# A change to a kernel

A Trainium2 kernel in raw Bass. Each change is traced through the code before it is run; then its result is given, and at the end why.

## The inputs

From the reference program:

~~~python
kernel_name = 'mk_cond_resid_d2_seqx_r2_fb6e60'
~~~

The reference program's inputs, by name, type and shape:

~~~text
x: float32 [8, 512, 512]
cond_1024: float32 [8, 512]
L0_cond_Wx: float32 [512, 2048]
L0_cond_Wh: float32 [512, 2048]
L0_cond_b: float32 [2048]
L1_cond_conv_b: float32 [512]
L1_cond_Wp: float32 [512, 128]
L1_cond_bp: float32 [128]
L1_cond_Ws: float32 [512, 64]
L1_cond_bs: float32 [64]
L1_cond_A_log: float32 [64]
L1_cond_dt_log: float32 [64]
L1_cond_Wo: float32 [64, 512]
L1_cond_bo: float32 [512]
~~~

## The kernel

This version passes the check below. Parts that the changes do not touch are left out, as marked.

~~~python
import concourse.bass as bass
from concourse import mybir
from contextlib import ExitStack
def lstm_ssm_kernel(nc: bass.Bass, x, cond, Wx, Wh, b, conv_b, Wp, bp, Ws, bs, A_log, dt_log, Wo, bo, out):
    f32 = mybir.dt.float32
    f32r = mybir.dt.float32r
    f16 = mybir.dt.float16
    bf16 = mybir.dt.bfloat16
    i32 = mybir.dt.int32
    ALU = mybir.AluOpType
    ACT = mybir.ActivationFunctionType
    NB, T, D, H, G, N = 8, 512, 512, 512, 4, 64
    KC = D // 128
    TB = 32
    NBLK = T // TB
    COLS = NB * TB
    TAPS = 8
    HALO = (TAPS - 1) * NB
    ROW = HALO + COLS
    TT = TB // 2
    NG = T // TT
    SC = 4096.0
    XR = 4
    HS = 4
    SERIES = 7
    ctx = ExitStack()
    with ctx:
        def sb(name, shape, dt=f32):
            return ctx.enter_context(nc.sbuf_tensor(name, shape, dt))
        def bank(name):
            return ctx.enter_context(nc.psum_tensor(name, [128, 512], f32))
        def sem(name):
            return ctx.enter_context(nc.semaphore(name))
# ... lines 34 to 38 left out
        xh = sb("xh", [128, 2, KC, 128], f32r)
        xl = sb("xl", [128, 2, KC, 128], f32r)
        xs = sb("xs", [128, KC, 512])
        seed = sb("seed", [128, 2, TT // 2, 2, 256])
        mask = sb("mask", [128, 2])
        yt = sb("yt", [128, XR, KC, ROW])
        h32 = sb("h32", [128, KC, HS, NB])
# ... lines 46 to 48 left out
        cvot = sb("cvot", [128, 2048])
        xn = sb("xn", [128, 2, D])
        wp = sb("wp", [128, KC, 2 * N])
        ws = sb("ws", [128, KC, N])
        woa = sb("woa", [N + 1, D])
        vec = sb("vec", [52, 128])
        vecT = sb("vecT", [128, 52])
        sml = sb("sml", [5, N])
        smT = sb("smT", [N, 5])
        smC = sb("smC", [128, 2])
# ... lines 59 to 61 left out
        top = sb("top", [128, 8])
# ... lines 63 to 79 left out
        dec = sb("dec", [N, TB])
        dtv = sb("dtv", [N, 2])
        decay = sb("decay", [N, 1])
        cv = cvot[:, 0:KC * COLS].rearrange("p (c n) -> p c n", c=KC)
        ot = cvot[:, KC * COLS:2048].rearrange("p (i d) -> p i d", i=2)
        scratch = nc.dram_tensor("xw_rows", [2, KC, 128, 512], f32, kind="Internal").ap()
        rec = [bank("recA"), bank("recB")]
# ... lines 87 to 89 left out
        pbc = bank("pbc")
# ... lines 91 to 93 left out
        s_late = sem("s_late")
        s_wx = [sem(f"s_wx{g}") for g in range(G)]
        s_wh = [sem(f"s_wh{k}") for k in range(KC)]
        s_bias = sem("s_bias")
        s_rows = [sem(f"s_rows{c}") for c in range(KC)]
        s_seedin = sem("s_seedin")
        s_out = [sem(f"s_out{i}") for i in range(2)]
        s_zero, s_ident = sem("s_zero"), sem("s_ident")
        s_os = [sem(f"s_os{q}") for q in range(2)]
        s_h32 = [sem(f"s_h32{q}") for q in range(2)]
        s_rec = [sem(f"s_rec{q}") for q in range(2)]
        s_xtr, s_xmm = sem("s_xtr"), sem("s_xmm")
        s_umm, s_bcmm, s_omm = sem("s_umm"), sem("s_bcmm"), sem("s_omm")
        s_vt, s_st, s_bits, s_top = sem("s_vt"), sem("s_st"), sem("s_bits"), sem("s_top")
        s_tr = [sem(f"s_tr{q}") for q in range(2)]
        s_add = [sem(f"s_add{q}") for q in range(2)]
# ... lines 110 to 112 left out
        s_h = [sem(f"s_h{q}") for q in range(2)]
        s_max, s_scale, s_wlo, s_first, s_bl, s_hz, s_mask = (
            sem(n) for n in ("s_max", "s_scale", "s_wlo", "s_first", "s_bl", "s_hz", "s_mask"))
        s_yadd, s_halo, s_conv = sem("s_yadd"), sem("s_halo"), sem("s_conv")
        s_wxh, s_wxl, s_xlow = sem("s_wxh"), sem("s_wxl"), sem("s_xlow")
        s_vecT, s_smT, s_ones, s_dec = (sem(n) for n in ("s_vecT", "s_smT", "s_ones", "s_dec"))
        s_den, s_rcp, s_w, s_w2, s_ser, s_sp = (sem(n) for n in ("s_den", "s_rcp", "s_w", "s_w2", "s_ser", "s_sp"))
# ... lines 120 to 122 left out
        s_seed = [sem(f"s_seed{q}") for q in range(2)]
        s_whi = sem("s_whi")
        s_xev, s_wev, s_oev = sem("s_xev"), sem("s_wev"), sem("s_oev")
        s_abs, s_pos, s_ssig, s_ct, s_usb = (sem(n) for n in ("s_abs", "s_pos", "s_ssig", "s_ct", "s_usb"))
        convb_col = lambda c: vecT[:, 16 + c:17 + c]
        cond_col = lambda k, c: vecT[:, 20 + 4 * k + c:21 + 4 * k + c]
        wxv = Wx.rearrange("(k p) (g c n) -> p k g c n", p=128, g=G, c=KC)
        whv = Wh.rearrange("(k p) n -> p k n", p=128)
        wxm = [[w[:, :, :].rearrange("p k (g c j u) -> p k c j g u", g=G, c=KC, j=4) for w in (wxh, wxl)]][0]
        bm = bhl[:, :].rearrange("p (g c j u) -> p c j g u", g=G, c=KC, j=4)
        wst = seed[:, :, :, :, :].rearrange("p s t q f -> p (s t q f)").rearrange("p (k n) -> p k n", k=KC)
        def steps_of(a, m, i):
            return a[:, TB * m + TT * i:TB * m + TT * i + TT, :]
        def stage(c):
            flat = cvot[:, :] if c % 2 else yt[:, 2:4, :, :].rearrange("p m k r -> p (m k r)")[:, 0:KC * H]
            return flat.rearrange("p (k g n) -> p k g n", k=KC, g=G)
        def due(t, first, rate, count):
            return range(max(0, (t - first) * rate), min(count, (t - first + 1) * rate))
        LAST = NBLK - 2
        pieces = [(n, 0, TB) for n in range(NBLK - 1)] + [(NBLK - 1, a, e) for a, e in ((0, 16), (16, 32))]
        NP = len(pieces)
        pieces_of = {n: [i for i, p in enumerate(pieces) if p[0] == n] for n in range(NBLK)}
        MANY = (5, 7, 12)
        EARLY = 8
        def span(i):
            n, a, e = pieces[i]
            return n, a, e, NB * (e - a)
        def parts_of(i):
            n, a, e, cols = span(i)
            down = list(range(TAPS - 1, -1, -1))
            return [(a, e, down)] if i < NP - 1 else [(a, e - 2 * HS, down), (e - 2 * HS, e, down[::-1])]
        def conv_order(i):
            groups = ((0, 1), (2, 3)) if i < LAST else (range(KC),)
            order = [(part, c, z) for part in range(len(parts_of(i))) for cs in groups for z in range(TAPS) for c in cs]
            if i == NP - 1:
                late = [(1, c, z) for cs in ((0, 1), (2, 3)) for z in range(TAPS // 2, TAPS) for c in cs]
                order[-len(late):] = late
            return order
        conv_count = {}
        for i in range(NP):
            for part, c, z in conv_order(i):
                conv_count[i, c, part, z] = len(conv_count) + 1
        def rcp_parts(key):
            return 1 if key < 2 or span(key - 2)[3] <= COLS // 2 else 4
        rcp_count = [sum(rcp_parts(f) for f in range(key + 1)) for key in range(NP + 2)]
        def soft_order(key):
            return ["abs", "pos", "sig"], ["den"] + ["rcp"] * rcp_parts(key) + ["w", "w2", "top"] + ["term"] * SERIES + ["sum"]
        def post_order(i):
            on_act, on_dve = soft_order(i + 2)
            return ["u"] + on_act + ["c"] + on_dve + ["drive"] + ["scan"] * NB + ["ys"]
        par_order = sum(soft_order(0), []) + ["dtv"] + sum(soft_order(1), []) + ["dtv", "decay"]
        PAR = (6, 3)
        conv_when, post_when, u_when, bc_when, out_when = {}, {}, {}, {}, {}
        begin = T - TB - 1
        for i, (n, a, e) in enumerate(pieces):
            if i < LAST:
                base = TB * n + TB
                conv_when[i] = [(0, KC * TAPS, base + 1, 2)]
                u_when[i] = [base + 10 + k for k in range(KC)]
                bc_when[i] = [base + z for z in (14, 15, 17, 18)]
                post_when[i] = (base + 19, 2)
                out_when[n, 0] = (base + 36, base + 37, base + 38)
                out_when[n, 1] = (base + 39, base + 41, base + 42)
                continue
            many = MANY[i - LAST]
            slot = max(begin + 1, TB * n + e)
            jobs = len(conv_order(i))
            conv_when[i] = []
            rest = 0
            if i == NP - 1:
                slot = max(begin + 1, T - 2 * HS)
                conv_when[i].append((0, KC * TAPS, slot, EARLY))
                slot = max(slot + KC * TAPS // 8, T - HS)
                conv_when[i].append((KC * TAPS, 3 * KC * TAPS // 2, slot, EARLY))
                slot = max(slot + 2, T)
                rest = 3 * KC * TAPS // 2
            u_when[i] = [slot + 1] * KC
            conv_when[i].append((rest, jobs, slot, many))
            slot += (jobs - rest - 1) // many + 1
            gap = (2, 1, 0)[i - LAST]
            bc_when[i] = [slot + gap * k // 2 for k in range(KC)]
            begin = slot + 3 * gap // 2 + 1
            post_when[i] = (begin, many)
            slot = begin + (len(post_order(i)) - 1) // many + 2
            if i == LAST:
# ... lines 208 to 212 left out
        END = slot + 1
        def x_base(g):
            return TT * (g - 2) + 1
        def ev_when(g):
            return x_base(g) + KC - 1
        load_of = [0] * (END + 1)
        for i in range(NP):
            if i < LAST:
                for k in range(KC):
                    load_of[u_when[i][k]] += 2
                    load_of[bc_when[i][k]] += 2
        for (n, i), when in out_when.items():
            load_of[when[0]] += 2
            load_of[when[1]] += 2
# ... lines 227 to 240 left out
        def tiles_done(t):
            return sum(1 for j in range(quota[t][1]) if project[j][1:] == (KC - 1, 3))
        block = ctx.enter_context(nc.Block())
        @block.sync
        def _(sync):
            def load_x(g):
                if g >= 2:
                    sync.wait_ge(s_xtr, g - 1)
                sync.dma_start(xn[:, g % 2, :], steps_of(x, g // 2, g % 2)).then_inc(s_xn[g % 2], 16)
            def rows_out(g, c):
                sync.wait_ge(s_wev, KC * g + c + 1)
                sync.dma_start(scratch[g % 2, c, :, :], xs[:, c, :]).then_inc(s_rows[c], 16)
            def rows_back(g, c):
                if c == 0 and g >= 2:
                    sync.wait_ge(s_seed[1], TT * (g - 1))
                if c == 0 and g == 0:
                    sync.wait_ge(s_whi, KC)
                    sync.wait_ge(s_wlo, KC)
                sync.wait_ge(s_rows[c], 16 * (g + 1))
                back = scratch[g % 2, c, :, :].rearrange("(t q) (j f) -> j q t f", q=2 * NB, j=4)
                for j in range(4):
                    sync.dma_start(seed[32 * j:32 * j + 2 * NB, g % 2, :, c // 2, 128 * (c % 2):128 * (c % 2) + 128],
                                   back[j]).then_inc(s_seedin, 16)
            load_x(0)
            load_x(1)
            sync.dma_start(vec[0:16, :], b.rearrange("(r p) -> r p", p=128)).then_inc(s_par, 16)
# ... lines 267 to 273 left out
                sync.dma_start(xs[z:z + 1, :, :].rearrange("p c n -> p (c n)"),
                               b.rearrange("(a n) -> a n", a=1)).then_inc(s_bias, 16)
            for k in range(KC):
                sync.dma_start(wst[:, k, :], whv[:, k, :]).then_inc(s_wh[k], 16)
            for c in range(KC):
                if c >= 2:
                    sync.wait_ge(s_wxl, c - 1)
                for k in range(KC):
                    sync.dma_start(stage(c)[:, k, :, :], wxv[:, k, :, c, :]).then_inc(s_wx[c], 16)
            for c in range(KC):
                rows_out(0, c)
                if c:
                    rows_back(0, c - 1)
            rows_back(0, KC - 1)
            sync.dma_start(wp[:, :, :], Wp.rearrange("(k p) n -> p k n", p=128)).then_inc(s_late, 16)
            sync.dma_start(ws[:, :, :], Ws.rearrange("(k p) n -> p k n", p=128)).then_inc(s_late, 16)
            sync.dma_start(woa[0:N, :], Wo).then_inc(s_late, 16)
            sync.dma_start(woa[N:N + 1, :], bo.rearrange("(a n) -> a n", a=1)).then_inc(s_late, 16)
            sync.dma_start(smC[N:2 * N, 0:1], bp[N:2 * N].rearrange("(p a) -> p a", a=1)).then_inc(s_late, 16)
            sync.dma_start(smC[N:2 * N, 1:2], bs.rearrange("(p a) -> p a", a=1)).then_inc(s_late, 16)
            load_x(2)
            load_x(3)
            for t in range(END):
                if t % TT == TT // 2 and 4 <= t // TT + 3 < NG:
                    load_x(t // TT + 3)
                if t < T - TT:
                    for c in range(tiles_done(t - 1) if t % TT else 0, tiles_done(t)):
                        rows_out(t // TT + 1, c)
                        rows_back(t // TT + 1, c)
                for n in range(NBLK):
                    for i in range(2):
                        if out_when[n, i][2] == t:
# ... lines 306 to 311 left out
        def _(pool):
            pool.memset(ident[:, :], 0.0).then_inc(s_zero, 1)
            pool.wait_ge(s_zero, 1)
            pool.affine_select(out=ident[:, :], in_=ident[:, :], compare_op=ALU.not_equal, fill=1.0, base=0,
                               pattern=[[-1, 128]], channel_multiplier=1).then_inc(s_ident, 1)
            for t in range(T):
                pool.wait_ge(s_tg[0], t + 1)
                pool.tensor_scalar(osc[0][:, :], act[0][:, 2, :], 1.0, SC, ALU.add, ALU.mult).then_inc(s_os[0], 1)
                for q in range(2):
                    pool.wait_ge(s_tc[q], t + 1)
                    pool.wait_ge(s_os[q], t + 1)
                    if t % HS == 0 and t and q == 0:
                        pool.wait_ge(s_yadd, t // HS)
                    pool.tensor_tensor(h32[:, 2 * q:2 * q + 2, t % HS, :],
                                       osc[q][:, :].rearrange("p (c b) -> p c b", c=2),
                                       tc[q][:, :].rearrange("p (c b) -> p c b", c=2), ALU.mult).then_inc(s_h32[q], 1)
        @block.tensor
        def _(pe):
# ... lines 330 to 352 left out
            def recur(t, half, k):
                if half == 0 and k % 2 == 0:
                    pe.wait_ge(s_h[k // 2], t + 1)
                if k == 0:
                    pe.wait_ge(s_seed[half], t + 1)
                for h in (h0b if t == 0 else [hb[(t - 1) % 2]]):
                    for w in (whi, wlo):
                        for j in range(4):
                            ins = pe.matmul(rec[half][32 * j:32 * j + 2 * NB, 0:256].rearrange("p (c f) -> p c f", c=2),
                                            h[:, k, :],
                                            w[:, k, :, :].rearrange("p (c j) f -> p c j f", j=4)[:, 2 * half:2 * half + 2, j, :],
                                            start=False, stop=(k == KC - 1), skip_group_check=True)
                if k == KC - 1:
                    ins.then_inc(s_rec[half], 1)
            def y_u(i, k):
                n, a, e, cols = span(i)
                if k == 0:
                    pe.wait_ge(s_yadd, (TB * n + e - 1) // HS + 1)
                    if i:
                        pe.wait_ge(s_usb, i)
                for z in range(2):
                    some = slice(z * cols // 2, z * cols // 2 + cols // 2)
                    src = yt[:, n % XR, k, HALO + NB * a:HALO + NB * e]
                    ins = pe.matmul(pu[N * z:N * z + N, some], ws[:, k, :], src[:, some],
                                    start=(k == 0), stop=(k == KC - 1))
                if k == KC - 1:
                    ins.then_inc(s_umm, 1)
            def y_bc(i, k):
                n, a, e, cols = span(i)
                if k == 0 and i:
                    pe.wait_ge(s_ct, i)
                pe.wait_ge(s_conv, max(conv_count[i, k, p, TAPS - 1] for p in range(len(parts_of(i)))))
                ins = pe.matmul(pbc[:, 0:cols], wp[:, k, :], cv[:, k, 0:cols], start=(k == 0), stop=(k == KC - 1))
                if k == KC - 1:
                    ins.then_inc(s_bcmm, 1)
            def o_residual(n, i, c):
                if c == 0:
                    pe.wait_ge(s_yadd, (TB * n + TT * i + TT - 1) // HS + 1)
                    if (n, i) != (0, 0):
                        pe.wait_ge(s_oev, 2 * n + i)
                pe.matmul(po[:, 128 * c:128 * c + 128], yt[:, n % XR, c, HALO + 128 * i:HALO + 128 * i + 128],
                          ident[:, :], start=(c == 0), stop=False, is_transpose=True)
# ... lines 395 to 402 left out
            def beside(t):
                for i in range(NP):
                    for k in range(KC):
                        if u_when[i][k] == t:
                            y_u(i, k)
                    for k in range(KC):
                        if bc_when[i][k] == t:
                            y_bc(i, k)
                for n in range(NBLK):
                    for i in range(2):
                        if out_when[n, i][0] == t:
                            for c in range(KC):
                                o_residual(n, i, c)
                        for z in range(2):
                            if out_when[n, i][1 + z] == t:
                                o_matmul(n, i, z)
                for g in range(2, NG):
                    for k in range(KC):
                        if x_base(g) + k == t:
                            x_transpose(g, k)
                for c, k, part in project[slice(*quota[t])]:
                    x_project(t // TT + 1, c, k, part)
# ... lines 425 to 441 left out
            for t in range(END):
# ... lines 443 to 448 left out
                    recur(t, 1, 1)
                    recur(t, 1, 2)
                    recur(t, 1, 3)
                if t == TB:
                    pe.wait_ge(s_late, 16 * 6)
                beside(t)
        @block.scalar
        def _(act_eng):
# ... lines 457 to 473 left out
            def x_rows(g, c):
# ... lines 475 to 481 left out
                act_eng.activation(dst[:, :, 0:3, :], src[:, :, 0:3, :], ACT.Copy, scale=scale[:, 2:3])
                act_eng.activation(dst[:, :, 3, :], src[:, :, 3, :], ACT.Copy, scale=scale[:, 3:4]).then_inc(s_wev, 1)
            def seeds(t, q):
                if t % TT == 0 and q == 0:
                    act_eng.wait_ge(s_seedin, 256 * (t // TT + 1))
                act_eng.activation(rec[q][:, 0:256], seed[:, t // TT % 2, t % TT // 2, q, :],
                                   ACT.Copy, scale=mask[:, t % 2:t % 2 + 1]).then_inc(s_seed[q], 1)
            def soft(key, name, src, bias, cols):
                if name == "abs":
                    act_eng.activation(av[:, 0:cols], src, ACT.Abs, bias=bias).then_inc(s_abs, 1)
                elif name == "pos":
                    act_eng.activation(sp[:, 0:cols], src, ACT.Relu, bias=bias).then_inc(s_pos, 1)
                elif name == "sig":
                    act_eng.wait_ge(s_abs, key + 1)
                    act_eng.activation(sg[:, 0:cols], av[:, 0:cols], ACT.Sigmoid, scale=-1.0).then_inc(s_ssig, 1)
            def post(i, name):
                n, a, e, cols = span(i)
                half = cols // 2
                if name == "u":
                    act_eng.wait_ge(s_umm, i + 1)
                    if i:
                        act_eng.wait_ge(s_scan, i)
                    else:
                        act_eng.wait_ge(s_dtv, 2)
                        act_eng.wait_ge(s_late, 16 * 6)
                    act_eng.activation(us[:, 0:half], pu[0:N, 0:half], ACT.Identity, bias=smT[:, 2:3])
                    act_eng.activation(us[:, half:cols], pu[N:2 * N, half:cols], ACT.Identity,
                                       bias=smC[N:2 * N, 1:2]).then_inc(s_usb, 1)
                elif name == "c":
                    if i:
                        act_eng.wait_ge(s_ys, i)
                    act_eng.activation(ct[:, 0:cols], pbc[N:2 * N, 0:cols], ACT.Tanh,
                                       bias=smC[N:2 * N, 0:1]).then_inc(s_ct, 1)
                else:
                    if name == "abs":
                        act_eng.wait_ge(s_bcmm, i + 1)
                    soft(i + 2, name, pbc[0:N, 0:cols], smT[:, 0:1], cols)
            def param(j):
                key = 0 if j < par_order.index("dtv") else 1
                col = (4, 3)[key]
                if par_order[j] == "abs":
                    if key:
                        act_eng.wait_ge(s_dtv, 1)
                    else:
                        act_eng.wait_ge(s_smT, 1)
                soft(key, par_order[j], smT[:, col:col + 1], 0.0, 1)
# ... lines 528 to 532 left out
            def beside(t):
                for i in range(NP):
                    order = post_order(i)
                    for j in due(t, *post_when[i], len(order)):
                        post(i, order[j])
                for j in due(t, *PAR, len(par_order)):
                    param(j)
                for n in range(NBLK):
                    for i in range(2):
                        if out_when[n, i][2] == t:
                            o_store(n, i)
                for g in range(2, NG):
                    for part in range(2):
                        if ev_when(g) + part == t:
                            x_evacuate(g, part)
                for c, k, part in project[slice(*quota[t])]:
                    if part == 3:
                        x_rows(t // TT + 1, c)
            def gates(t, q):
                act_eng.wait_ge(s_add[q], t + 1)
                act_eng.activation(act[q][:, 0:G, :].rearrange("p g n -> p (g n)"),
                                   pre[q][:, :, :, :].rearrange("p g c b -> p (g c b)"), ACT.Tanh, scale=gain).then_inc(s_tg[q], 1)
            def opened(t):
                act_eng.wait_ge(s_tg[1], t + 1)
                act_eng.activation(osc[1][:, :], act[1][:, 2, :], ACT.Copy, bias=SC, scale=SC).then_inc(s_os[1], 1)
            def tanh_c(t, q):
                act_eng.wait_ge(s_c[q], t + 2)
                act_eng.activation(tc[q][:, :], act[q][:, 4, :], ACT.Tanh, scale=0.5).then_inc(s_tc[q], 1)
# ... lines 561 to 565 left out
            act_eng.reg_load(gain, scale[0:1, 1:2].bitcast(i32))
            for k in range(KC):
                dst = whi[:, k, :, :].rearrange("p c (g u) -> p g c u", g=G)
                src = wst[:, k, :].rearrange("p (g c u) -> p g c u", g=G, u=32)
                act_eng.activation(dst[:, 0:3, :, :], src[:, 0:3, :, :], ACT.Copy, scale=scale[:, 0:1])
                act_eng.activation(dst[:, 3, :, :], src[:, 3, :, :], ACT.Copy, scale=top[:, 7:8]).then_inc(s_whi, 1)
            for c in range(KC):
                x_rows(0, c)
# ... lines 574 to 590 left out
        def _(dve):
            def x_low(g, part):
                m, i = g // 2, g % 2
                if part == 0:
                    dve.wait_ge(s_xev, g + 1)
                    if g >= 2:
                        dve.wait_ge(s_xmm, KC * (g - 1))
                ks = slice(2 * part, 2 * part + 2)
                ins = dve.tensor_tensor(xl[:, g % 2, ks, :], yt[:, m % XR, ks, HALO + 128 * i:HALO + 128 * i + 128],
                                        xh[:, g % 2, ks, :].bitcast(f32), ALU.subtract)
                if part:
                    ins.then_inc(s_xlow, 1)
# ... lines 603 to 610 left out
            def w_low(k):
                dve.wait_ge(s_whi, k + 1)
                for g in range(G):
                    ins = dve.scalar_tensor_tensor(
                        wlo[:, k, :, :].rearrange("p c (g u) -> p g c u", g=G)[:, g, :, :],
                        wst[:, k, :].rearrange("p (g c u) -> p g c u", g=G, u=32)[:, g, :, :],
                        top[:, 7:8] if g == 3 else scale[:, 0:1],
                        whi[:, k, :, :].rearrange("p c (g u) -> p g c u", g=G)[:, g, :, :], ALU.mult, ALU.subtract)
                ins.then_inc(s_wlo, 1)
            def open_(t, q):
                dve.wait_ge(s_rec[q], t + 1)
                dve.transpose(tr[q][:, :, :, :, :].rearrange("p c g z b -> p (c g z b)"),
                              rec[q][:, 0:256]).then_inc(s_tr[q], 1)
# ... lines 624 to 653 left out
            def y_halo(n):
                if n == 0:
                    dve.memset(yt[:, 0, :, 0:HALO], 0.0).then_inc(s_halo, 1)
                    return
                dve.wait_ge(s_yadd, TB * n // HS)
                dve.tensor_copy(yt[:, n % XR, :, 0:HALO], yt[:, (n - 1) % XR, :, COLS:ROW]).then_inc(s_halo, 1)
            def conv(i, part, c, z):
                n, a, e, cols = span(i)
                lo, hi, taps = parts_of(i)[part]
                k = taps[z]
                cvv = cv[:, c, NB * (lo - a):NB * (hi - a)]
                src = yt[:, n % XR, c, NB * (lo + k):NB * (hi + k)]
                last = hi - 1 + k - (TAPS - 1)
                if last >= 0 and (z == 0 or part):
                    dve.wait_ge(s_yadd, (TB * n + last) // HS + 1)
                if z == 0:
                    dve.wait_ge(s_halo, n + 1)
                    if i:
                        dve.wait_ge(s_bcmm, i)
                    dve.tensor_scalar(cvv, src, cond_col(k, c), convb_col(c), ALU.mult, ALU.add).then_inc(s_conv, 1)
                else:
                    dve.wait_ge(s_conv, conv_count[i, c, part, z - 1])
                    dve.scalar_tensor_tensor(cvv, src, cond_col(k, c), cvv, ALU.mult, ALU.add).then_inc(s_conv, 1)
            def soft(key, name, z, cols):
                S = lambda a: a[:, 0:cols]
                if name == "den":
                    dve.wait_ge(s_ssig, key + 1)
                    dve.tensor_scalar(S(av), S(sg), -1.0, 2.0, ALU.mult, ALU.add).then_inc(s_den, 1)
                elif name == "rcp":
                    some = slice(z * cols // rcp_parts(key), (z + 1) * cols // rcp_parts(key))
                    dve.wait_ge(s_den, key + 1)
                    dve.reciprocal(acc[:, some], av[:, some]).then_inc(s_rcp, 1)
                elif name == "w":
                    dve.wait_ge(s_rcp, rcp_count[key])
                    dve.tensor_tensor(S(sg), S(sg), S(acc), ALU.mult).then_inc(s_w, 1)
                elif name == "w2":
                    dve.wait_ge(s_w, key + 1)
                    dve.tensor_tensor(S(w2), S(sg), S(sg), ALU.mult).then_inc(s_w2, 1)
                elif name == "top":
                    dve.wait_ge(s_w2, key + 1)
                    dve.tensor_scalar(S(acc), S(w2), 1.0 / (2 * SERIES + 1), None, ALU.mult).then_inc(s_ser, 1)
                elif name == "term":
                    i = SERIES - 1 - z
                    dve.wait_ge(s_ser, (SERIES + 1) * key + 1 + z)
                    dve.scalar_tensor_tensor(S(acc), S(acc), 1.0 / (2 * i + 1), S(w2) if i else S(sg),
                                             ALU.add, ALU.mult).then_inc(s_ser, 1)
                elif name == "sum":
                    dve.wait_ge(s_ser, (SERIES + 1) * (key + 1))
                    dve.wait_ge(s_pos, key + 1)
                    dve.scalar_tensor_tensor(S(sp), S(acc), 2.0, S(sp), ALU.mult, ALU.add).then_inc(s_sp, 1)
            def post(i, name, z):
                n, a, e, cols = span(i)
                if name == "drive":
                    dve.wait_ge(s_sp, i + 3)
                    dve.wait_ge(s_usb, i + 1)
                    dve.scalar_tensor_tensor(sp[:, 0:cols], sp[:, 0:cols], dtv[:, 0:1], us[:, 0:cols],
                                             ALU.mult, ALU.mult).then_inc(s_drive, 1)
                elif name == "scan":
                    if z == 0:
                        dve.wait_ge(s_drive, i + 1)
                    init = 0.0
                    if i:
                        before = pieces[i - 1][2] - pieces[i - 1][1]
                        init = st[:, (i - 1) % 2, before - 1, z:z + 1]
                    ins = dve.tensor_tensor_scan(st[:, i % 2, 0:e - a, z], dec[:, 0:e - a], sp[:, z:cols:NB], init,
                                                 ALU.mult, ALU.add)
                    if z == NB - 1:
                        ins.then_inc(s_scan, 1)
                elif name == "ys":
                    dve.wait_ge(s_scan, i + 1)
                    dve.wait_ge(s_ct, i + 1)
                    if n >= 2:
                        dve.wait_ge(s_omm, 2 * (n - 2) + 2)
                    dve.tensor_tensor(ys[0:N, n % 2, NB * a:NB * e], ct[:, 0:cols],
                                      st[:, i % 2, 0:e - a, :].rearrange("p t b -> p (t b)"),
                                      ALU.mult).then_inc(s_ys, 1)
                else:
                    soft(i + 2, name, z, cols)
            def param(j):
                key = 0 if j <= par_order.index("dtv") else 1
                name = par_order[j]
                if name == "dtv":
                    dve.wait_ge(s_sp, key + 1)
                    dve.tensor_copy(dtv[:, key:key + 1], sp[:, 0:1]).then_inc(s_dtv, 1)
                elif name == "decay":
                    dve.wait_ge(s_dtv, 2)
                    dve.tensor_tensor(decay[:, :], dtv[:, 0:1], dtv[:, 1:2], ALU.mult).then_inc(s_dec, 1)
                    dve.wait_ge(s_dec, 2)
                    dve.tensor_scalar(decay[:, :], decay[:, :], -1.0, 1.0, ALU.mult, ALU.add).then_inc(s_dec, 1)
                    dve.wait_ge(s_dec, 3)
                    dve.tensor_scalar(dec[:, :], dec[:, :], decay[:, 0:1], None, ALU.mult).then_inc(s_dec, 1)
                else:
                    z = par_order[:j].count(name) - key * (SERIES if name == "term" else 1)
                    soft(key, name, z, 1)
            def beside(t):
                if (t + 1) % TB == 0 and t + 1 < T:
                    y_halo((t + 1) // TB)
                for i in range(NP):
                    order = conv_order(i)
                    for lo, hi, first, rate in conv_when[i]:
                        for j in due(t, first, rate, hi - lo):
                            conv(i, *order[lo + j])
                    order = post_order(i)
                    for j in due(t, *post_when[i], len(order)):
                        post(i, order[j], order[:j].count(order[j]))
                for g in range(2, NG):
                    for part in range(2):
                        if ev_when(g) + 2 + part == t:
                            x_low(g, part)
                for j in due(t, *PAR, len(par_order)):
                    param(j)
            dve.memset(ys[N:N + 1, :, :], 1.0).then_inc(s_ones, 1)
            dve.memset(dec[:, :], 1.0).then_inc(s_dec, 1)
            for q in range(2):
                dve.memset(act[q][:, 4, :], 0.0).then_inc(s_c[q], 1)
# ... lines 769 to 805 left out
                dve.sem_inc(s_h[q], 1)
            for k in range(KC):
                dve.wait_ge(s_wh[k], 16)
                dve.tensor_reduce(top[:, k:k + 1], wst[:, k, :], mybir.AxisListType.X, ALU.max,
                                  apply_absolute_value=True).then_inc(s_max, 1)
            dve.wait_ge(s_max, KC)
            dve.tensor_reduce(top[:, 4:5], top[:, 0:KC], mybir.AxisListType.X, ALU.max).then_inc(s_max, 1)
            dve.wait_ge(s_ident, 1)
            dve.wait_ge(s_max, KC + 1)
# ... lines 815 to 853 left out
_INS = ['x', 'cond_1024', 'L0_cond_Wx', 'L0_cond_Wh', 'L0_cond_b', 'L1_cond_conv_b', 'L1_cond_Wp', 'L1_cond_bp',
        'L1_cond_Ws', 'L1_cond_bs', 'L1_cond_A_log', 'L1_cond_dt_log', 'L1_cond_Wo', 'L1_cond_bo']
_OUTS = [((8, 512, 512), 'float32')]
def kernel(**inputs):
# ... lines 858 to 863 left out
    for name in _INS:
        a = _np.ascontiguousarray(inputs[name])
        arrays[f"in_{name}_dram"] = a
        args.append(nc.dram_tensor(f"in_{name}_dram", a.shape, _mybir.dt.from_np(a.dtype), kind="ExternalInput").ap())
    for i, (shape, dtype) in enumerate(_OUTS):
        dt = _mybir.dt.from_np(_np.dtype(dtype))
        args.append(nc.dram_tensor(f"out_{i}_dram", shape, dt, kind="ExternalOutput").ap())
# ... lines 871 to 875 left out
~~~

## The check

Each version is built for the chip and then run in the instruction-level simulator with its race detector on. The run must end, and the outputs must be finite and agree with the reference within bounds. A version can fail by a data race, a semaphore race, a deadlock, NaN or inf, wrong values, a read of memory that it has not written, or a refusal by the build. The simulator fills memory that was never written with NaN and refuses most reads of bytes that still belong to an earlier tile. The race detector takes semaphore waits and drains, with what follows from them, as order. Queue order serves between TensorE's matmuls and transposes, except in the row-tile case below; on another engine it does not order a compute instruction's write after an earlier compute instruction's read, whatever the distance. It also counts as data races, when nothing orders them, two engines on one PSUM bank and 32-partition quadrant, reads included; two matmuls from different row tiles of one tiling mode into one bank and quadrant; and two Pool instructions in which different Q7 cores both read or both write the same 16 partitions, the cores being counted from each operand's start partition. A wait on an engine's compute instruction covers its earlier compute instructions. Most reads of SBUF or PSUM bytes last written under another tensor's name are refused, padding included.

## Change 1, to the kernel above

~~~diff
--- before.py
+++ after.py
@@ -19,6 +19,7 @@
     ROW = HALO + COLS
     TT = TB // 2
     NG = T // TT
+    TS = 8
     SC = 4096.0
     XR = 4
     HS = 4
@@ -39,7 +40,7 @@
         xh = sb("xh", [128, 2, KC, 128], f32r)
         xl = sb("xl", [128, 2, KC, 128], f32r)
         xs = sb("xs", [128, KC, 512])
-        seed = sb("seed", [128, 2, TT // 2, 2, 256])
+        seed = sb("seed", [128, 2, TS // 2, 2, 256])
         mask = sb("mask", [128, 2])
         yt = sb("yt", [128, XR, KC, ROW])
         h32 = sb("h32", [128, KC, HS, NB])
@@ -49,6 +50,7 @@
         cvot = sb("cvot", [128, 2048])
         xn = sb("xn", [128, 2, D])
         wp = sb("wp", [128, KC, 2 * N])
+        wpk = sb("wpk", [128, TAPS, KC, 2 * N])
         ws = sb("ws", [128, KC, N])
         woa = sb("woa", [N + 1, D])
         vec = sb("vec", [52, 128])
@@ -80,7 +82,6 @@
         dec = sb("dec", [N, TB])
         dtv = sb("dtv", [N, 2])
         decay = sb("decay", [N, 1])
-        cv = cvot[:, 0:KC * COLS].rearrange("p (c n) -> p c n", c=KC)
         ot = cvot[:, KC * COLS:2048].rearrange("p (i d) -> p i d", i=2)
         scratch = nc.dram_tensor("xw_rows", [2, KC, 128, 512], f32, kind="Internal").ap()
         rec = [bank("recA"), bank("recB")]
@@ -96,14 +97,14 @@
         s_wh = [sem(f"s_wh{k}") for k in range(KC)]
         s_bias = sem("s_bias")
         s_rows = [sem(f"s_rows{c}") for c in range(KC)]
-        s_seedin = sem("s_seedin")
+        s_seedin = [sem(f"s_seedin{z}") for z in range(2)]
         s_out = [sem(f"s_out{i}") for i in range(2)]
         s_zero, s_ident = sem("s_zero"), sem("s_ident")
         s_os = [sem(f"s_os{q}") for q in range(2)]
         s_h32 = [sem(f"s_h32{q}") for q in range(2)]
         s_rec = [sem(f"s_rec{q}") for q in range(2)]
         s_xtr, s_xmm = sem("s_xtr"), sem("s_xmm")
-        s_umm, s_bcmm, s_omm = sem("s_umm"), sem("s_bcmm"), sem("s_omm")
+        s_umm, s_bcmm, s_omm, s_cbmm = sem("s_umm"), sem("s_bcmm"), sem("s_omm"), sem("s_cbmm")
         s_vt, s_st, s_bits, s_top = sem("s_vt"), sem("s_st"), sem("s_bits"), sem("s_top")
         s_tr = [sem(f"s_tr{q}") for q in range(2)]
         s_add = [sem(f"s_add{q}") for q in range(2)]
@@ -113,7 +114,7 @@
         s_h = [sem(f"s_h{q}") for q in range(2)]
         s_max, s_scale, s_wlo, s_first, s_bl, s_hz, s_mask = (
             sem(n) for n in ("s_max", "s_scale", "s_wlo", "s_first", "s_bl", "s_hz", "s_mask"))
-        s_yadd, s_halo, s_conv = sem("s_yadd"), sem("s_halo"), sem("s_conv")
+        s_yadd, s_halo, s_wpk, s_cb = sem("s_yadd"), sem("s_halo"), sem("s_wpk"), sem("s_cb")
         s_wxh, s_wxl, s_xlow = sem("s_wxh"), sem("s_wxl"), sem("s_xlow")
         s_vecT, s_smT, s_ones, s_dec = (sem(n) for n in ("s_vecT", "s_smT", "s_ones", "s_dec"))
         s_den, s_rcp, s_w, s_w2, s_ser, s_sp = (sem(n) for n in ("s_den", "s_rcp", "s_w", "s_w2", "s_ser", "s_sp"))
@@ -130,7 +131,8 @@
         whv = Wh.rearrange("(k p) n -> p k n", p=128)
         wxm = [[w[:, :, :].rearrange("p k (g c j u) -> p k c j g u", g=G, c=KC, j=4) for w in (wxh, wxl)]][0]
         bm = bhl[:, :].rearrange("p (g c j u) -> p c j g u", g=G, c=KC, j=4)
-        wst = seed[:, :, :, :, :].rearrange("p s t q f -> p (s t q f)").rearrange("p (k n) -> p k n", k=KC)
+        wst = [seed[:, k, :, :, :].rearrange("p t q f -> p (t q f)") if k < 2 else
+               wpk[:, 4 * k - 8:4 * k - 4, :, :].rearrange("p z c n -> p (z c n)") for k in range(KC)]
         def steps_of(a, m, i):
             return a[:, TB * m + TT * i:TB * m + TT * i + TT, :]
         def stage(c):
@@ -142,26 +144,18 @@
         pieces = [(n, 0, TB) for n in range(NBLK - 1)] + [(NBLK - 1, a, e) for a, e in ((0, 16), (16, 32))]
         NP = len(pieces)
         pieces_of = {n: [i for i, p in enumerate(pieces) if p[0] == n] for n in range(NBLK)}
-        MANY = (5, 7, 12)
+        MANY = (4, 6, 12)
         EARLY = 8
         def span(i):
             n, a, e = pieces[i]
             return n, a, e, NB * (e - a)
-        def parts_of(i):
+        def conv_order(i):
             n, a, e, cols = span(i)
-            down = list(range(TAPS - 1, -1, -1))
-            return [(a, e, down)] if i < NP - 1 else [(a, e - 2 * HS, down), (e - 2 * HS, e, down[::-1])]
-        def conv_order(i):
-            groups = ((0, 1), (2, 3)) if i < LAST else (range(KC),)
-            order = [(part, c, z) for part in range(len(parts_of(i))) for cs in groups for z in range(TAPS) for c in cs]
-            if i == NP - 1:
-                late = [(1, c, z) for cs in ((0, 1), (2, 3)) for z in range(TAPS // 2, TAPS) for c in cs]
-                order[-len(late):] = late
-            return order
-        conv_count = {}
-        for i in range(NP):
-            for part, c, z in conv_order(i):
-                conv_count[i, c, part, z] = len(conv_count) + 1
+            if i < NP - 1:
+                return [(c, k, a, e) for k in range(TAPS) for c in range(KC)]
+            reach = [min(e, e - HS + TAPS - 1 - k) for k in range(TAPS)]
+            return ([(c, k, a, reach[k]) for k in range(TAPS) for c in range(KC)] +
+                    [(c, k, reach[k], e) for k in range(TAPS) for c in range(KC) if reach[k] < e])
         def rcp_parts(key):
             return 1 if key < 2 or span(key - 2)[3] <= COLS // 2 else 4
         rcp_count = [sum(rcp_parts(f) for f in range(key + 1)) for key in range(NP + 2)]
@@ -172,36 +166,34 @@
             return ["u"] + on_act + ["c"] + on_dve + ["drive"] + ["scan"] * NB + ["ys"]
         par_order = sum(soft_order(0), []) + ["dtv"] + sum(soft_order(1), []) + ["dtv", "decay"]
         PAR = (6, 3)
-        conv_when, post_when, u_when, bc_when, out_when = {}, {}, {}, {}, {}
-        begin = T - TB - 1
+        WPK = (14, 2)
+        CB = 24
+        conv_when, post_when, u_when, out_when = {}, {}, {}, {}
+        begin = T - TB + 1
         for i, (n, a, e) in enumerate(pieces):
+            jobs = len(conv_order(i))
             if i < LAST:
                 base = TB * n + TB
-                conv_when[i] = [(0, KC * TAPS, base + 1, 2)]
+                slow = i < LAST - 2
+                conv_when[i] = [(0, 12, base + 5, 2), (12, jobs, base + 11, 1)] if slow else [(0, jobs, base + 5, 2)]
                 u_when[i] = [base + 10 + k for k in range(KC)]
-                bc_when[i] = [base + z for z in (14, 15, 17, 18)]
-                post_when[i] = (base + 19, 2)
-                out_when[n, 0] = (base + 36, base + 37, base + 38)
-                out_when[n, 1] = (base + 39, base + 41, base + 42)
+                slot = base + (31 if slow else 21)
+                post_when[i] = (slot, 2)
+                out_when[n, 0] = (slot + 17, slot + 18, slot + 19)
+                out_when[n, 1] = (slot + 20, slot + 22, slot + 23)
                 continue
             many = MANY[i - LAST]
             slot = max(begin + 1, TB * n + e)
-            jobs = len(conv_order(i))
-            conv_when[i] = []
-            rest = 0
             if i == NP - 1:
-                slot = max(begin + 1, T - 2 * HS)
-                conv_when[i].append((0, KC * TAPS, slot, EARLY))
-                slot = max(slot + KC * TAPS // 8, T - HS)
-                conv_when[i].append((KC * TAPS, 3 * KC * TAPS // 2, slot, EARLY))
-                slot = max(slot + 2, T)
-                rest = 3 * KC * TAPS // 2
-            u_when[i] = [slot + 1] * KC
-            conv_when[i].append((rest, jobs, slot, many))
-            slot += (jobs - rest - 1) // many + 1
-            gap = (2, 1, 0)[i - LAST]
-            bc_when[i] = [slot + gap * k // 2 for k in range(KC)]
-            begin = slot + 3 * gap // 2 + 1
+                conv_when[i] = [(0, KC * TAPS, T - HS, EARLY), (KC * TAPS, jobs, T, jobs)]
+                u_when[i] = [T] * KC
+                slot = T + 1
+            else:
+                rate = (3, 5)[i - LAST]
+                conv_when[i] = [(0, jobs, slot, rate)]
+                u_when[i] = [slot + 1] * KC
+                slot += (jobs - 1) // rate + 1
+            begin = slot
             post_when[i] = (begin, many)
             slot = begin + (len(post_order(i)) - 1) // many + 2
             if i == LAST:
@@ -220,7 +212,9 @@
             if i < LAST:
                 for k in range(KC):
                     load_of[u_when[i][k]] += 2
-                    load_of[bc_when[i][k]] += 2
+            for lo, hi, first, rate in conv_when[i]:
+                for j in range(lo, hi):
+                    load_of[first + (j - lo) // rate] += 2
         for (n, i), when in out_when.items():
             load_of[when[0]] += 2
             load_of[when[1]] += 2
@@ -249,18 +243,22 @@
                 sync.dma_start(xn[:, g % 2, :], steps_of(x, g // 2, g % 2)).then_inc(s_xn[g % 2], 16)
             def rows_out(g, c):
                 sync.wait_ge(s_wev, KC * g + c + 1)
+                if c == 0 and g >= 2:
+                    for z in range(2):
+                        sync.wait_ge(s_seedin[z], 256 * (g - 1))
                 sync.dma_start(scratch[g % 2, c, :, :], xs[:, c, :]).then_inc(s_rows[c], 16)
-            def rows_back(g, c):
-                if c == 0 and g >= 2:
-                    sync.wait_ge(s_seed[1], TT * (g - 1))
-                if c == 0 and g == 0:
-                    sync.wait_ge(s_whi, KC)
-                    sync.wait_ge(s_wlo, KC)
+            def rows_back(g, c, z):
+                if c == 0:
+                    if 2 * g + z >= 2:
+                        sync.wait_ge(s_seed[1], TS * (2 * g + z - 1))
+                    elif z == 0:
+                        sync.wait_ge(s_whi, KC)
+                        sync.wait_ge(s_wlo, KC)
                 sync.wait_ge(s_rows[c], 16 * (g + 1))
                 back = scratch[g % 2, c, :, :].rearrange("(t q) (j f) -> j q t f", q=2 * NB, j=4)
                 for j in range(4):
-                    sync.dma_start(seed[32 * j:32 * j + 2 * NB, g % 2, :, c // 2, 128 * (c % 2):128 * (c % 2) + 128],
-                                   back[j]).then_inc(s_seedin, 16)
+                    sync.dma_start(seed[32 * j:32 * j + 2 * NB, z, :, c // 2, 128 * (c % 2):128 * (c % 2) + 128],
+                                   back[j, :, TS // 2 * z:TS // 2 * z + TS // 2, :]).then_inc(s_seedin[z], 16)
             load_x(0)
             load_x(1)
             sync.dma_start(vec[0:16, :], b.rearrange("(r p) -> r p", p=128)).then_inc(s_par, 16)
@@ -274,7 +272,7 @@
                 sync.dma_start(xs[z:z + 1, :, :].rearrange("p c n -> p (c n)"),
                                b.rearrange("(a n) -> a n", a=1)).then_inc(s_bias, 16)
             for k in range(KC):
-                sync.dma_start(wst[:, k, :], whv[:, k, :]).then_inc(s_wh[k], 16)
+                sync.dma_start(wst[k], whv[:, k, :]).then_inc(s_wh[k], 16)
             for c in range(KC):
                 if c >= 2:
                     sync.wait_ge(s_wxl, c - 1)
@@ -283,8 +281,10 @@
             for c in range(KC):
                 rows_out(0, c)
                 if c:
-                    rows_back(0, c - 1)
-            rows_back(0, KC - 1)
+                    rows_back(0, c - 1, 0)
+            rows_back(0, KC - 1, 0)
+            for c in range(KC):
+                rows_back(0, c, 1)
             sync.dma_start(wp[:, :, :], Wp.rearrange("(k p) n -> p k n", p=128)).then_inc(s_late, 16)
             sync.dma_start(ws[:, :, :], Ws.rearrange("(k p) n -> p k n", p=128)).then_inc(s_late, 16)
             sync.dma_start(woa[0:N, :], Wo).then_inc(s_late, 16)
@@ -294,12 +294,15 @@
             load_x(2)
             load_x(3)
             for t in range(END):
+                if t % TT == 0 and TT <= t < T:
+                    for c in range(KC):
+                        rows_back(t // TT, c, 1)
                 if t % TT == TT // 2 and 4 <= t // TT + 3 < NG:
                     load_x(t // TT + 3)
                 if t < T - TT:
                     for c in range(tiles_done(t - 1) if t % TT else 0, tiles_done(t)):
                         rows_out(t // TT + 1, c)
-                        rows_back(t // TT + 1, c)
+                        rows_back(t // TT + 1, c, 0)
                 for n in range(NBLK):
                     for i in range(2):
                         if out_when[n, i][2] == t:
@@ -377,13 +380,30 @@
                                     start=(k == 0), stop=(k == KC - 1))
                 if k == KC - 1:
                     ins.then_inc(s_umm, 1)
-            def y_bc(i, k):
+            def conv_bias():
+                pe.wait_ge(s_late, 16 * 6)
+                pe.wait_ge(s_vecT, 1)
+                for c in range(KC):
+                    ins = pe.matmul(pbc[:, 0:1], wp[:, c, :], convb_col(c), start=(c == 0), stop=(c == KC - 1))
+                ins.then_inc(s_cbmm, 1)
+            def conv(i, j):
                 n, a, e, cols = span(i)
-                if k == 0 and i:
-                    pe.wait_ge(s_ct, i)
-                pe.wait_ge(s_conv, max(conv_count[i, k, p, TAPS - 1] for p in range(len(parts_of(i)))))
-                ins = pe.matmul(pbc[:, 0:cols], wp[:, k, :], cv[:, k, 0:cols], start=(k == 0), stop=(k == KC - 1))
-                if k == KC - 1:
+                order = conv_order(i)
+                c, k, lo, hi = order[j]
+                if j == 0:
+                    if i == 0:
+                        pe.wait_ge(s_cb, 2)
+                        pe.wait_ge(s_wpk, TAPS * KC)
+                    else:
+                        pe.wait_ge(s_ct, i)
+                    pe.wait_ge(s_halo, n + 1)
+                last = hi - 1 + k - (TAPS - 1)
+                if last >= 0:
+                    pe.wait_ge(s_yadd, (TB * n + last) // HS + 1)
+                ins = pe.matmul(pbc[:, NB * (lo - a):NB * (hi - a)], wpk[:, k, c, :],
+                                yt[:, n % XR, c, NB * (lo + k):NB * (hi + k)],
+                                start=(j == 0), stop=(j == len(order) - 1), skip_group_check=True)
+                if j == len(order) - 1:
                     ins.then_inc(s_bcmm, 1)
             def o_residual(n, i, c):
                 if c == 0:
@@ -405,9 +425,9 @@
                     for k in range(KC):
                         if u_when[i][k] == t:
                             y_u(i, k)
-                    for k in range(KC):
-                        if bc_when[i][k] == t:
-                            y_bc(i, k)
+                    for lo, hi, first, rate in conv_when[i]:
+                        for j in due(t, first, rate, hi - lo):
+                            conv(i, lo + j)
                 for n in range(NBLK):
                     for i in range(2):
                         if out_when[n, i][0] == t:
@@ -449,8 +469,8 @@
                     recur(t, 1, 1)
                     recur(t, 1, 2)
                     recur(t, 1, 3)
-                if t == TB:
-                    pe.wait_ge(s_late, 16 * 6)
+                if t == CB:
+                    conv_bias()
                 beside(t)
         @block.scalar
         def _(act_eng):
@@ -482,9 +502,9 @@
                 act_eng.activation(dst[:, :, 0:3, :], src[:, :, 0:3, :], ACT.Copy, scale=scale[:, 2:3])
                 act_eng.activation(dst[:, :, 3, :], src[:, :, 3, :], ACT.Copy, scale=scale[:, 3:4]).then_inc(s_wev, 1)
             def seeds(t, q):
-                if t % TT == 0 and q == 0:
-                    act_eng.wait_ge(s_seedin, 256 * (t // TT + 1))
-                act_eng.activation(rec[q][:, 0:256], seed[:, t // TT % 2, t % TT // 2, q, :],
+                if t % TS == 0 and q == 0:
+                    act_eng.wait_ge(s_seedin[t // TS % 2], 256 * (t // TT + 1))
+                act_eng.activation(rec[q][:, 0:256], seed[:, t // TS % 2, t % TS // 2, q, :],
                                    ACT.Copy, scale=mask[:, t % 2:t % 2 + 1]).then_inc(s_seed[q], 1)
             def soft(key, name, src, bias, cols):
                 if name == "abs":
@@ -566,7 +586,7 @@
             act_eng.reg_load(gain, scale[0:1, 1:2].bitcast(i32))
             for k in range(KC):
                 dst = whi[:, k, :, :].rearrange("p c (g u) -> p g c u", g=G)
-                src = wst[:, k, :].rearrange("p (g c u) -> p g c u", g=G, u=32)
+                src = wst[k].rearrange("p (g c u) -> p g c u", g=G, u=32)
                 act_eng.activation(dst[:, 0:3, :, :], src[:, 0:3, :, :], ACT.Copy, scale=scale[:, 0:1])
                 act_eng.activation(dst[:, 3, :, :], src[:, 3, :, :], ACT.Copy, scale=top[:, 7:8]).then_inc(s_whi, 1)
             for c in range(KC):
@@ -613,7 +633,7 @@
                 for g in range(G):
                     ins = dve.scalar_tensor_tensor(
                         wlo[:, k, :, :].rearrange("p c (g u) -> p g c u", g=G)[:, g, :, :],
-                        wst[:, k, :].rearrange("p (g c u) -> p g c u", g=G, u=32)[:, g, :, :],
+                        wst[k].rearrange("p (g c u) -> p g c u", g=G, u=32)[:, g, :, :],
                         top[:, 7:8] if g == 3 else scale[:, 0:1],
                         whi[:, k, :, :].rearrange("p c (g u) -> p g c u", g=G)[:, g, :, :], ALU.mult, ALU.subtract)
                 ins.then_inc(s_wlo, 1)
@@ -657,23 +677,15 @@
                     return
                 dve.wait_ge(s_yadd, TB * n // HS)
                 dve.tensor_copy(yt[:, n % XR, :, 0:HALO], yt[:, (n - 1) % XR, :, COLS:ROW]).then_inc(s_halo, 1)
-            def conv(i, part, c, z):
-                n, a, e, cols = span(i)
-                lo, hi, taps = parts_of(i)[part]
-                k = taps[z]
-                cvv = cv[:, c, NB * (lo - a):NB * (hi - a)]
-                src = yt[:, n % XR, c, NB * (lo + k):NB * (hi + k)]
-                last = hi - 1 + k - (TAPS - 1)
-                if last >= 0 and (z == 0 or part):
-                    dve.wait_ge(s_yadd, (TB * n + last) // HS + 1)
-                if z == 0:
-                    dve.wait_ge(s_halo, n + 1)
-                    if i:
-                        dve.wait_ge(s_bcmm, i)
-                    dve.tensor_scalar(cvv, src, cond_col(k, c), convb_col(c), ALU.mult, ALU.add).then_inc(s_conv, 1)
-                else:
-                    dve.wait_ge(s_conv, conv_count[i, c, part, z - 1])
-                    dve.scalar_tensor_tensor(cvv, src, cond_col(k, c), cvv, ALU.mult, ALU.add).then_inc(s_conv, 1)
+            def scaled(j):
+                k, c = j // KC, j % KC
+                if j == 0:
+                    dve.wait_ge(s_late, 16 * 6)
+                dve.tensor_scalar(wpk[:, k, c, :], wp[:, c, :], cond_col(k, c), None, ALU.mult).then_inc(s_wpk, 1)
+            def bias_sum():
+                dve.wait_ge(s_cbmm, 1)
+                dve.tensor_tensor(smT[:, 0:1], smT[:, 0:1], pbc[0:N, 0:1], ALU.add).then_inc(s_cb, 1)
+                dve.tensor_tensor(smC[N:2 * N, 0:1], smC[N:2 * N, 0:1], pbc[N:2 * N, 0:1], ALU.add).then_inc(s_cb, 1)
             def soft(key, name, z, cols):
                 S = lambda a: a[:, 0:cols]
                 if name == "den":
@@ -749,10 +761,6 @@
                 if (t + 1) % TB == 0 and t + 1 < T:
                     y_halo((t + 1) // TB)
                 for i in range(NP):
-                    order = conv_order(i)
-                    for lo, hi, first, rate in conv_when[i]:
-                        for j in due(t, first, rate, hi - lo):
-                            conv(i, *order[lo + j])
                     order = post_order(i)
                     for j in due(t, *post_when[i], len(order)):
                         post(i, order[j], order[:j].count(order[j]))
@@ -762,6 +770,10 @@
                             x_low(g, part)
                 for j in due(t, *PAR, len(par_order)):
                     param(j)
+                for j in due(t, *WPK, TAPS * KC):
+                    scaled(j)
+                if t == CB + 1:
+                    bias_sum()
             dve.memset(ys[N:N + 1, :, :], 1.0).then_inc(s_ones, 1)
             dve.memset(dec[:, :], 1.0).then_inc(s_dec, 1)
             for q in range(2):
@@ -806,7 +818,7 @@
                 dve.sem_inc(s_h[q], 1)
             for k in range(KC):
                 dve.wait_ge(s_wh[k], 16)
-                dve.tensor_reduce(top[:, k:k + 1], wst[:, k, :], mybir.AxisListType.X, ALU.max,
+                dve.tensor_reduce(top[:, k:k + 1], wst[k], mybir.AxisListType.X, ALU.max,
                                   apply_absolute_value=True).then_inc(s_max, 1)
             dve.wait_ge(s_max, KC)
             dve.tensor_reduce(top[:, 4:5], top[:, 0:KC], mybir.AxisListType.X, ALU.max).then_inc(s_max, 1)
~~~

### Trace

**Step 1. Hunks in order.**
- `TS = 8`; `seed` becomes `[128, 2, 4, 2, 256]`; new SBUF `wpk [128, 8, 4, 128]`; the view `cv` goes.
- `s_seedin` becomes two semaphores; `s_cbmm`, `s_wpk`, `s_cb` are added; `s_conv` goes.
- `wst` becomes four views: k 0,1 in `seed`, k 2,3 in `wpk`.
- `parts_of` and `conv_count` go; `conv_order` gives (c, k, lo, hi). `MANY`, `conv_when`, `post_when`, `u_when`, `out_when` and `load_of` move.
- Sync: `rows_out` gains a wait; `rows_back` takes a half z; z=1 is issued at t%16==0.
- PE: `conv_bias` and `conv` write `pbc`; `y_bc` goes. The `s_late` wait moves to t=24.
- ACT: `seeds` indexes by `TS`. DVE: `conv` goes; `scaled` and `bias_sum` arrive.

**Step 2. Space and semaphores.** `seed` falls from 8192 to 4096 floats per partition, and `wpk` adds 8·4·128 = 4096. The net is 0 bytes. Three more semaphores are used; the printed list is far below 256.

**Step 3. Staging views.** `seed[:, k]` holds 4·2·256 = 2048 floats, which is one row of Wh. `wpk[:, 0:4]` and `wpk[:, 4:8]` hold 4·4·128 = 2048 each. Does `seeds`, which reads all 128 partitions, meet unwritten bytes in partitions 32j+16 to 32j+31? The DMAs `wst[0]` and `wst[1]` fill both slots of `seed` entirely, under its own name, with finite weights, and the mask covers those rows as before. Closed.

**Step 4. May `scaled` overwrite the Wh rows in `wpk`?** Their readers are the absolute-max reduce, the `whi` activations on ACT and `w_low` on DVE. A DVE write after an earlier DVE read needs a wait or an explicit drain. `scaled(0)` has `dve.wait_ge(s_late, 16 * 6)`. The late DMAs are issued after `rows_back(0, 0, 0)`, where sync waits `s_whi` ≥ 4 and `s_wlo` ≥ 4. Both reader sets are covered, and `wp` has landed. The jobs run at t=14..29, 32 increments in all; `conv(0, 0)` at t=37 waits `s_wpk` 32.

**Step 5. Seed halves.** `back[j]` is [16, 8, 128]; its slice 4z:4z+4 gives [16, 4, 128], matching `seed[32j:32j+16, z, :, c // 2, ...]`. Each (g, z) adds 4·4·16 = 256. `seeds(0)` waits `s_seedin[0]` 256, `seeds(8)` waits `s_seedin[1]` 256, `seeds(16)` waits `s_seedin[0]` 512, and t=504 waits `s_seedin[1]` 8192. These agree.
WAR: for m = 2g+z, sync waits `s_seed[1]` ≥ 8(m−1). Slot z was last read by steps 8(m−2) to 8(m−1)−1, so the count is exact. For m=1 the slot held only Wh, released by the waits for m=0.

**Step 6. Can increments of different groups meet one `s_seedin` wait?** Group m is issued only after the `s_seed[1]` count that follows ACT's full wait on group m−2 of the same z. At most one group per semaphore is in flight, waited at its total. The Trainium skill (DMA: Bandwidth & Descriptors) says that only the full count means landed; that is what is used.

**Step 7. Scratch reuse.** `rows_out(g, 0)` overwrites `scratch[g % 2]`, read by both halves of group g−2. It waits 256(g−1) on both semaphores; for g=2 that is 256 each. The z=1 half of g−2 was issued at t=16(g−2), earlier in sync order. At t=16g the `s_rows[c]` value 16(g+1) has been reached.

**Step 8. Does the later sync wait block the loop?** `rows_back(g+1, 0, 0)` may hold sync until step 16g+7 is seeded. Those steps need half (g, 1) only from 16g+8, and it was issued by t=16g. `load_x(g+3)` feeds transposes from 16(g+1)+1 on. No cycle appears. The exact `quota` lines are left out.

**Step 9. `conv_bias` and `bias_sum`.** PE at t=24 waits `s_late` and `s_vecT`, writes `pbc[:, 0:1]` over four matmuls, start on the first. DVE at t=25 waits `s_cbmm`; each add has one PSUM input, and partitions 64..127 match on all operands for `smC`. `smC` landed by `s_late`; `smT` reached DVE through ACT's `s_smT` wait and the parameter chain, which runs t=6..17. PE's first conv waits `s_cb` 2, so it touches neither bank nor bias early. ACT reads both biases after `s_bcmm`, which follows. Algebra: Wpᵀ·conv_b is added to bp in both halves, as the old sum did. Writers of `vecT` and any earlier user of `pbc` are left out.

**Step 10. Accumulation in `pbc`.** For pieces 0..15, job 0 has start and covers all columns (256, or 128 for piece 15). For piece 16, reach = min(32, 35−k): 32 for k=0..3, then 31, 30, 29, 28. Job 0 covers columns 0..127, setting every bit. The remainders [31,32) to [28,32) complete k=4..7. Each (c, k) therefore covers all columns once. The source offset `NB * (lo + k)` equals the old one. No other start falls in this bank during the group.

**Step 11. PSUM handover.** Piece i job 0 waits `s_ct` ≥ i. ACT order is u, abs, pos, sig, c, so `c` covers the earlier reads of `pbc`. `s_bcmm` rises on the last job, and abs waits it.

**Step 12. Timing for deadlock.** Piece 0: conv 37..62, post from 63. Piece 1's conv starts at 69, its `s_ct` need issued at 65. Piece 11: post 415, c at 417; piece 12's conv at 421. Piece 14: conv 482..492, post 493..500, c at 494; piece 15's conv 496..502, post 503. Piece 16's conv 508..511 waits `s_ct` 16, issued at 503, and `s_yadd` 127. `y_halo` waits at t=32n−1 for all steps up to t, so the add is issued on DVE by then; group 127 precedes PE's wait at 508. At T=512 `s_yadd` 128 is needed, and no recurrence remains.

**Step 13. `yt` slots now read by PE.** Block m−4 is read by PE until 32m−45 (residual). ACT refills slot m%4 near 32m−28 after PE transposes issued from 32m−31 on; the evacuation's waits are left out, but it needs those transposes, and a wait on them covers PE's earlier reads. `y_halo(n)` at 32n−1 follows `open_` waits on `s_rec`, later on PE than conv of n−4. PE waits `s_halo` n+1 for its data.

**Step 14. DVE self-waits lost with `conv`.** Does `scan` write `st[i % 2]` unordered after `ys(i−2)`? `rcp` waits `s_den` and the terms wait `s_ser` of piece i, covering all earlier DVE work. `den` overwriting `av` is reached by ACT's `s_scan` wait. These do not depend on `s_conv`.

**Step 15. Output times.** Piece 13 outputs at 486..492; `ys` of n=15 needs `s_omm` 28, issued on PE by 491, and runs from 503. `ot` is still the upper half of `cvot`.

**Step 16. Weighing.** No fault was found. The riskiest new access is the write of `wpk` over staged Wh, closed by `dve.wait_ge(s_late, 16 * 6)` behind sync's `s_wlo` wait. What remains is the unseen `quota`, `vecT` and early `pbc` use. The forecast is a pass.

Verdict before the run: it passes the check (chance of passing: 82 in 100).

### Result

The version passed the check. It also gave the right result on a Trainium2 chip.

## Why change 1 passed

A near version failed with a semaphore race:

~~~text
SemaphoreRace: Activation (I-44671) waits for semaphore $117 s_seedin >= 256, which can be met by SP (I-92) (incremented it to 16), SP (I-93) (incremented it to 32), SP (I-94) (incremented it to 48), SP (I-95) (incremented it to 64), SP (I-99) (incremented it to 80), SP (I-100) (incremented it to 96), SP (I-101) (incremented it to 112), SP (I-102) (incremented it to 128), SP (I-106) (incremented it to 144), SP (I-107) (incremented it to 160), SP (I-108) (incremented it to 176), SP (I-109) (incremented it to 192), SP (I-111) (incremented it to 208), SP (I-112) (incremented it to 224), SP (I-113) (incremented it to 240), SP (I-114) (incremented it to 256) and also by SP (I-92) (incremented it  [cut]
~~~

From that version to this one:

~~~diff
--- before.py
+++ after.py
@@ -98,5 +98,5 @@
         s_bias = sem("s_bias")
         s_rows = [sem(f"s_rows{c}") for c in range(KC)]
-        s_seedin = sem("s_seedin")
+        s_seedin = [sem(f"s_seedin{z}") for z in range(2)]
         s_out = [sem(f"s_out{i}") for i in range(2)]
         s_zero, s_ident = sem("s_zero"), sem("s_ident")
@@ -245,5 +245,6 @@
                 sync.wait_ge(s_wev, KC * g + c + 1)
                 if c == 0 and g >= 2:
-                    sync.wait_ge(s_seedin, 512 * (g - 1))
+                    for z in range(2):
+                        sync.wait_ge(s_seedin[z], 256 * (g - 1))
                 sync.dma_start(scratch[g % 2, c, :, :], xs[:, c, :]).then_inc(s_rows[c], 16)
             def rows_back(g, c, z):
@@ -258,5 +259,5 @@
                 for j in range(4):
                     sync.dma_start(seed[32 * j:32 * j + 2 * NB, z, :, c // 2, 128 * (c % 2):128 * (c % 2) + 128],
-                                   back[j, :, TS // 2 * z:TS // 2 * z + TS // 2, :]).then_inc(s_seedin, 16)
+                                   back[j, :, TS // 2 * z:TS // 2 * z + TS // 2, :]).then_inc(s_seedin[z], 16)
             load_x(0)
             load_x(1)
@@ -503,5 +504,5 @@
             def seeds(t, q):
                 if t % TS == 0 and q == 0:
-                    act_eng.wait_ge(s_seedin, 256 * (t // TS + 1))
+                    act_eng.wait_ge(s_seedin[t // TS % 2], 256 * (t // TT + 1))
                 act_eng.activation(rec[q][:, 0:256], seed[:, t // TS % 2, t % TS // 2, q, :],
                                    ACT.Copy, scale=mask[:, t % 2:t % 2 + 1]).then_inc(s_seed[q], 1)
~~~

The easiest place to break was the split seed load. `rows_back(0, c, 0)` and `rows_back(0, c, 1)` are both issued before the sync loop, and no wait on `s_seed[1]` separates them. Each half is 4·4 DMAs of 16, or 256.

The near version counted both halves on one `s_seedin`. ACT's wait for 256 could then be met by a mix of first-half and second-half completions. The message shows that wait with sixteen SP increments up to I-114 and a second way to reach it. The rest is cut, so it is only likely that the other set contains z=1 DMAs.

Here `then_inc(s_seedin[z], 16)` and `act_eng.wait_ge(s_seedin[t // TS % 2], 256 * (t // TT + 1))` give each half its own count. The next load on the same semaphore is held by `sync.wait_ge(s_seed[1], TS * (2 * g + z - 1))`, which follows ACT's full wait on the group two back. So at most one group per semaphore is in flight.

The deciding rule comes from the message: a wait must not be reachable with an increment that is ordered neither after the wait nor after the increments that the wait counts. The Trainium skill's DMA page gives the chip side: two DMAs in flight on one semaphore can pass a wait before the first has landed.

The old kernel loaded one 256 group at a time. Group 1 waited on `s_wev`, likely behind ACT's first seed wait.

The trace in hindsight. The forecast was right. Steps 5 and 6 decided it: 256 per half, a semaphore each, reuse held by `s_seed[1]`.

Step 7 is false for g=2: "The z=1 half of g−2 was issued at t=16(g−2)". Group 0's second half is issued before the loop, whose branch needs `TT <= t`; the order still holds.

Step 15 says ys for n=15 "runs from 503". The post work starts there; `ys` is the last of 28 jobs at six per step, so 507. Its "by 491" is early too: the second `o_matmul` of piece 13's last output is issued at t=492, and that is likely the one that raises `s_omm` (the line is left out). It is still well before 507.

Steps 8, 9, 12 and 13 leaned on left-out lines: `quota`, the `vecT` writers, earlier use of `pbc`, the add's place and the evacuation's waits. The pass settles these for the simulator, and the separate chip run gave the right result.

To carry over. When one DMA load is split into halves that can be in flight together, check for each semaphore that every increment a wait does not count is ordered after that wait or after the increments it counts, and recompute both the per-half total and the wait that releases the next group.
